# A change to a kernel

A Trainium2 kernel in raw Bass. Each change is traced through the code before it is run; then its result is given, and at the end why.

## The inputs

From the reference program:

~~~python
kernel_name = 'mk_gnn_ffn_d1_gnn_r8_7d8d88'
~~~

The reference program's inputs, by name, type and shape:

~~~text
x: float32 [1250, 512]
src: int32 [40000]
dst: int32 [40000]
L0_gnn_W1: float32 [512, 16]
L0_gnn_b1: float32 [16]
L0_gnn_W2: float32 [16, 512]
L0_gnn_b2: float32 [512]
L0_ffn_Wr: float32 [512, 8]
L0_ffn_br: float32 [8]
L0_ffn_W1: float32 [8, 512, 256]
L0_ffn_b1: float32 [8, 256]
L0_ffn_W2: float32 [8, 256, 512]
L0_ffn_b2: float32 [8, 512]
~~~

## The kernel

This version passes the check below. Parts that the changes do not touch are left out, as marked.

~~~python
import concourse.bass as bass
from concourse import mybir
from contextlib import ExitStack
F32 = mybir.dt.float32
BF16 = mybir.dt.bfloat16
I16 = mybir.dt.int16
I32 = mybir.dt.int32
ALU = mybir.AluOpType
ACT = mybir.ActivationFunctionType
X = mybir.AxisListType.X
N = 1250
D = 512
P = 128
NT = 10
TAIL = N - (NT - 1) * P
NB, EL, KE = 160, 250, 125
NC = 2 * NB
WD = 20
MC = NT * WD
GB, NG = 4, NB // 4
RING = 3
XB = 44
PR = 5
WS = 40
NWS, MS = NT * P // WS, NT * WS
NE, HID = 8, 256
SLOTS = (N - NE) // P + NE
ROW = D + 4
NOBODY = 1 << 20
EPS = 1e-5
GH = 16
G48 = 3 * GH
WC = GH + 8
def program(nc, x, edges, dst, gW1, gb1, gW2, gb2, Wr, br, fW1, fb1, fW2, fb2, out):
    ctx = ExitStack()
    with ctx:
        def sb(name, shape, dt):
            return ctx.enter_context(nc.sbuf_tensor(name, shape, dt))
        def sem(name):
            return ctx.enter_context(nc.semaphore(name))
        routed = nc.dram_tensor("routed", [SLOTS * P, ROW], F32, kind="Internal").ap()
        xt = sb("xt", [P, NT, ROW], F32)
        w1 = sb("w1", [P, NE, 4, HID], F32)
        w2 = sb("w2", [P, NE, 2, D], F32)
        b1t = sb("b1t", [P, 2, NE], F32)
        b2f = sb("b2f", [P, NE, D], F32)
        ct = [sb(f"ct{i}", [P, NT, NT * P], BF16) for i in range(2)]
        oh = sb("oh", [KE, RING, GB, P, 2], BF16)
        mvr = sb("mv", [P, RING * GB * MC * 2], BF16)
        mv = mvr[0:KE, :].rearrange("p (n g k c) -> p n g k c", n=RING, g=GB, k=MC)
        ir2 = sb("ir2", [KE, P, 2], I16)
        im2 = sb("im2", [KE, MC, 2], I16)
        R16 = sb("R16", [KE, NC], I16)
        Q16 = sb("Q16", [KE, NC], I16)
        G16 = sb("G16", [KE, NC], I16)
        D16 = sb("D16", [KE, NC], I16)
        row = sb("row", [1, 2, NB], F32)
        wl = sb("wl", [1, 8], F32)
        baseI = sb("baseI", [1, NB], I32)
        badI = sb("badI", [1, 2], I32)
        vio = sb("vio", [P, NT + 1], F32)
        onesf = sb("onesf", [P, P], F32)
        identf = sb("identf", [P, P], F32)
# ... lines 64 to 68 left out
        w0 = sb("w0", [P, 4, WC], F32)
        wc = sb("wc", [P, 4, WC], F32)
        w2t = sb("w2t", [P, 4, G48 + 1], F32)
# ... lines 72 to 80 left out
        st = sb("st", [P, NT, 6], F32)
        ag = sb("ag", [P, NT, 2], F32)
# ... lines 83 to 97 left out
        xnT = sb("xnT", [P, 2, D], F32)
        xs5 = sb("xs5", [P, SLOTS - 12, ROW], F32)
        def cut(region, n, cursor):
            a = region[:, cursor[0]:cursor[0] + n]
            cursor[0] += n
            return a
# ... lines 104 to 108 left out
        hq = xs5[0:KE, :, :].rearrange("p j c -> p (j c)")[:, 0:NT * NC // 2].bitcast(BF16).rearrange("p (q c) -> p q c", q=NT)
# ... lines 110 to 113 left out
        mm = cut(c1, 4, at)[0:NB // 2, :].rearrange("p (a h) -> p a h", a=2)
        dg = cut(c1, 2 * NB, at)[0:NB // 2, :].rearrange("p (a b h) -> p a b h", a=2, h=2)
# ... lines 116 to 121 left out
        yb = cut(c0, 4 * D, at).rearrange("p (a d) -> p a d", a=4)
        tw = xs5[0:KE, 0, 0:MS].bitcast(I16).rearrange("p (k two) -> p k two", two=2)
        K16 = xs5[0:KE, 1, 0:NC // 2].bitcast(I16)
        mvs = mvr[0:KE, :].rearrange("p (n a k c) -> p n a k c", n=RING, a=2, k=MS)
        def xs(j):
            return xs12[:, j, :] if j < 12 else xs5[:, j - 12, :]
        PS = [ctx.enter_context(nc.psum_tensor(f"ps{i}", [P, 512], F32)) for i in range(8)]
        pH = PS[6][:, 0:NT * WC].rearrange("p (q f) -> p q f", q=NT)
        pCs = PS[6][:, 0:WC]
        pWz = PS[6][0:G48, 0:NE]
        pBz = PS[6][:, NE:2 * NE]
        pX = [PS[0], PS[1], PS[3], PS[7]]
        pZ = PS[7][:, 0:NT * GH].rearrange("p (q f) -> p q f", q=NT)
        pBnd = PS[7][:, 0:2 * NB]
        pOut = PS[7][:, 0:NT]
        pBad = PS[5][0:1, 0:1]
        pDeg = PS[3][:, 0:NT]
        pA = [PS[4], PS[5], PS[2]]
        def window(b):
            return PS[b % PR][:, 0:MC]
        def columns(b):
            return window(b).rearrange("p (q i) -> p q i", q=NT)
        ABLK = [(0, 512), (512, 1024), (1024, 1280)]
        pLg = PS[6][:, 0:NT * NE].rearrange("p (q e) -> p q e", q=NT)
        pRk = PS[7][:, 0:NT * NE].rearrange("p (q e) -> p q e", q=NT)
        pCn = PS[3][:, 0:NE]
        s_edge = sem("s_edge")
        s_x = [sem(f"s_xl{i}") for i in range(4)]
        s_gw = sem("s_gw")
        s_w1 = sem("s_w1")
        s_w2 = sem("s_w2")
        s_it = sem("s_it")
        s_init = sem("s_init")
        s_pad = sem("s_pad")
        s_cst = sem("s_cst")
        s_s48 = sem("s_s48")
        s_pl = sem("s_pl")
        s_dv = sem("s_dv")
        s_dg = sem("s_dg")
        s_bnd = sem("s_bnd")
        s_zc = sem("s_zc")
        s_base = sem("s_base")
        s_hq = sem("s_hq")
        s_bn = sem("s_bn")
        s_ba = sem("s_ba")
        s_nw = sem("s_nw")
        s_cs = sem("s_cs")
        s_w2t = sem("s_w2t")
        s_wc = sem("s_wc")
        s_wz = sem("s_wz")
        s_xr = sem("s_xr")
        s_ve = sem("s_ve")
        s_sq = sem("s_sq")
        s_xp = sem("s_xp")
        s_xe = sem("s_xe")
        s_h = sem("s_h")
        s_xb = sem("s_xb")
# ... lines 179 to 220 left out
        def chain(eng, s):
            n = [0]
            def link(ins):
                n[0] += 1
                ins.then_inc(s, 1)
                eng.wait_ge(s, n[0])
            return link
        def bad(eng, name):
            r = eng.alloc_register(name)
            eng.wait_ge(s_flag, 1)
            eng.load([r], badI[0:1, 0:1])
            return r
        def places(eng, regs, b):
            eng.load(regs, baseI[0:1, b:b + len(regs)])
            return [eng.snap(r, min_val=0, max_val=N - 1) for r in regs]
        @block.sync
        def _(eng):
            eng.dma_start(eI.rearrange("p a c two -> p (a c two)").bitcast(I32), edges.rearrange("p a c -> p (a c)")).then_inc(s_edge, 16)
            eng.dma_start(dI, dst.rearrange("(b e) -> b e", b=NB // 2)).then_inc(s_edge, 16)
            eng.dma_start(w0[:, :, 0:GH], gW1.rearrange("(k p) f -> p k f", p=P)).then_inc(s_gw, 16)
            eng.dma_start(b2g[:, :], gb2.rearrange("(a d) -> a d", a=1).broadcast_to([P, D])).then_inc(s_gw, 16)
            eng.dma_start(b1g[:, :], gb1.rearrange("(a d) -> a d", a=1).broadcast_to([P, GH])).then_inc(s_gw, 16)
            for i in range(3):
                eng.dma_start(w2g[i * GH:(i + 1) * GH, :], gW2).then_inc(s_gw, 16)
            eng.dma_start(w0[:, :, GH:WC], Wr.rearrange("(k p) e -> p k e", p=P)).then_inc(s_gw, 16)
            eng.dma_start(w2g[G48:G48 + 1, :], gb2.rearrange("(a d) -> a d", a=1)).then_inc(s_gw, 16)
            eng.dma_start(brb[:, :], br.rearrange("(a e) -> a e", a=1).broadcast_to([P, NE])).then_inc(s_gw, 16)
            for e in range(NE):
                eng.dma_start(w1[:, e, :, :], fW1[e].rearrange("(k p) h -> p k h", p=P)).then_inc(s_w1, 16)
            for e in range(NE):
                eng.dma_start(w2[:, e, :, :], fW2[e].rearrange("(k p) o -> p k o", p=P)).then_inc(s_w2, 16)
            eng.dma_start(b1t[:, :, :], fb1).then_inc(s_w2, 16)
            eng.dma_start(b2f[:, :, :], fb2.rearrange("(a e) o -> a e o", a=1).broadcast_to([P, NE, D])).then_inc(s_w2, 16)
            eng.wait_ge(s_it, 1)
            for j in range(SLOTS):
                eng.dma_start(routed[j * P:(j + 1) * P, :], initr[:, :]).then_inc(s_init, 16)
            eng.wait_ge(s_scat, 16 * NT)
            for j in range(SLOTS):
                eng.dma_start(xs(j), routed[j * P:(j + 1) * P, :]).then_inc(s_xs[j], 16)
            for i in range(4):
                eng.wait_ge(s_out[i], 16 * len(range(i, SLOTS, 4)))
        @block.gpsimd
        def _(eng):
            eng.memset(identf[:, :], 0.0).then_inc(s_pl, 1)
            eng.memset(onesf[:, :], 1.0).then_inc(s_pl, 1)
            eng.iota(ir2[:, :, :], [[1, P], [0, 2]], base=0, channel_multiplier=0).then_inc(s_cst, 1)
            eng.iota(im2[:, :, :], [[1, MC], [0, 2]], base=0, channel_multiplier=0).then_inc(s_cst, 1)
            eng.wait_ge(s_pl, 2)
            eng.affine_select(out=identf[:, :], in_=identf[:, :], compare_op=ALU.not_equal, fill=1.0,
                              base=0, pattern=[[-1, P]], channel_multiplier=1).then_inc(s_cst, 1)
            eng.memset(ct[0][:, 5:NT, :].rearrange("p q d -> p (q d)").bitcast(F32), 0.0).then_inc(s_zc, 1)
            eng.memset(initr[:, 0:D + 2], 0.0).then_inc(s_pl, 1)
            eng.memset(initr[:, D + 2:ROW].bitcast(I32), NOBODY).then_inc(s_it, 1)
            eng.memset(xt[:, :, D + 3:ROW], 0.0).then_inc(s_pl, 1)
            eng.memset(identb[:, :], 0.0).then_inc(s_pl, 1)
            eng.memset(onesb[:, :], 1.0).then_inc(s_pl, 1)
            eng.memset(zerob[:, :], 0.0).then_inc(s_pl, 1)
            eng.memset(s48[:, :], 0.0).then_inc(s_pl, 1)
            eng.memset(upper[:, :], 1.0).then_inc(s_pl, 1)
            eng.memset(valid[:, :], 1.0).then_inc(s_pl, 1)
            eng.wait_ge(s_pl, 10)
            eng.affine_select(out=identb[:, :], in_=identb[:, :], compare_op=ALU.not_equal, fill=1.0,
                              base=0, pattern=[[-1, P]], channel_multiplier=1).then_inc(s_cst, 1)
            eng.affine_select(out=upper[:, :], in_=upper[:, :], compare_op=ALU.is_gt, fill=0.0,
                              base=0, pattern=[[1, P]], channel_multiplier=-1).then_inc(s_cst, 1)
            eng.iota(iotae[:, :, :], [[0, NT], [1, NE]], base=0, channel_multiplier=0,
                     allow_small_or_imprecise_dtypes=True).then_inc(s_cst, 1)
            eng.iota(k128[:, :, :], [[0, NE], [P, NT]], base=0, channel_multiplier=0,
                     allow_small_or_imprecise_dtypes=True).then_inc(s_cst, 1)
            eng.iota(iotaj[:, :, :], [[1, SLOTS], [0, NE]], base=0, channel_multiplier=0,
                     allow_small_or_imprecise_dtypes=True).then_inc(s_cst, 1)
            eng.iota(xt[:, :, D + 2].bitcast(I32), [[P, NT]], base=0, channel_multiplier=1).then_inc(s_cst, 1)
            for i in range(3):
                eng.affine_select(out=s48[:, :], in_=s48[:, :], compare_op=ALU.not_equal, fill=1.0,
                                  base=-GH * i, pattern=[[-1, GH]], channel_multiplier=1).then_inc(s_s48, 1)
                eng.wait_ge(s_s48, i + 1)
            eng.affine_select(out=valid[:, :], in_=valid[:, :], compare_op=ALU.is_gt, fill=0.0,
                              base=N, pattern=[[-P, NT]], channel_multiplier=-1).then_inc(s_cst, 1)
            eng.wait_ge(s_gw, 16 * 9)
            for q in range(NT):
                eng.wait_ge(s_bn, q + 1)
                eng.wait_ge(s_xp, q + 1)
                eng.tensor_tensor(xt[:, q, 0:D], xt[:, q, 0:D], b2g[:, :], ALU.add).then_inc(s_xb, 1)
            eng.wait_ge(s_init, 16 * SLOTS)
            eng.wait_ge(s_st, 1)
            eng.wait_ge(s_pos, 1)
            for q in range(NT):
                r = N - q * P if q == NT - 1 else P
                eng.indirect_dma_start(
                    out=routed, out_offset=bass.IndirectOffsetOnAxis(ap=posi[0:r, q:q + 1], axis=0),
                    in_=xt[0:r, q, :], in_offset=None).then_inc(s_scat, 16)
            for j in range(SLOTS):
                eng.wait_ge(s_f2, j + 1)
                eng.indirect_dma_start(
                    out=out, out_offset=bass.IndirectOffsetOnAxis(ap=xs(j)[:, D + 2:D + 3].bitcast(I32), axis=0),
                    in_=yb[:, j % 4, :], in_offset=None, bounds_check=N - 1, oob_is_err=False).then_inc(s_out[j % 4], 16)
        @block.scalar
        def _(eng):
            eng.wait_ge(s_pad, 1)
            for i in range(3):
                eng.dma_start(xt[:, 3 * i:3 * i + 3, 0:D],
                              x[3 * i * P:(3 * i + 3) * P, :].rearrange("(q p) d -> p q d", p=P)).then_inc(s_x[i], 16)
            eng.dma_start(xt[0:N - 9 * P, 9, 0:D], x[9 * P:N, :]).then_inc(s_x[3], 16)
            def transposed(n):
                eng.wait_ge(s_xp, n + 1)
                if n >= 2:
                    eng.wait_ge(s_h, n - 1)
                eng.activation(xnT[:, n % 2, :], PS[5][:, :], ACT.Copy).then_inc(s_xe, 1)
            regs = [eng.alloc_register(f"act_b{i}") for i in range(8)]
            eng.wait_ge(s_zc, 2)
            eng.wait_ge(s_base, 1)
            for b in range(NB):
                if b % 8 == 0:
                    base = places(eng, regs, b)
                if b == GB * 5 + 1:
                    eng.wait_ge(s_cs, 2)
                    eng.activation(w2t[:, :, :], PS[5][:, 0:4 * (G48 + 1)].rearrange("p (k f) -> p k f", k=4), ACT.Copy).then_inc(s_w2t, 1)
                if b == GB * 16:
                    eng.wait_ge(s_ve, 1)
                    eng.activation(sm[:, 1, :], sm[:, 0, :], ACT.Sqrt).then_inc(s_sq, 1)
                if (b - XB) % 8 == 5 and 0 <= (b - XB) // 8 < NT:
                    transposed((b - XB) // 8)
                eng.wait_ge(s_blk, b + 1)
                eng.wait_ge(s_ev, b)
                eng.activation(ct[0][:, :, bass.ds(base[b % 8] + 1, WD - 1)], columns(b)[:, :, 1:WD], ACT.Copy).then_inc(s_ev, 1)
            eng.wait_ge(s_ve, 2)
            eng.activation(sm[:, 1, :], sm[:, 0, :], ACT.Sqrt).then_inc(s_sq, 1)
            with eng.If_ne(bad(eng, "act_bad"), 0):
                eng.wait_ge(s_sve, 1)
                eng.activation(sm[:, 1, :], sm[:, 0, :], ACT.Sqrt).then_inc(s_ssq, 1)
            for layer in range(2):
                for i, (a, b) in enumerate(ABLK):
                    eng.wait_ge(s_ag, 3 * layer + i + 1)
                    eng.activation(aggT[0:G48, a:b], pA[i][0:G48, 0:b - a], ACT.Copy).then_inc(s_age, 1)
            eng.wait_ge(s_ve, 3)
            eng.activation(sm[:, 1, :], sm[:, 0, :], ACT.Sqrt).then_inc(s_sq, 1)
            def routed_t(j):
                eng.wait_ge(s_ft, j + 1)
                if j >= 2:
                    eng.wait_ge(s_fh, j - 1)
                eng.activation(xnT[:, j % 2, :], PS[j % 2][:, :], ACT.Copy).then_inc(s_fx, 1)
            def relu(j):
                eng.wait_ge(s_fp, j + 1)
                if j >= 2:
                    eng.wait_ge(s_fy, j - 1)
                for m in range(2):
                    last = eng.activation(hT[:, j % 2, m * P:(m + 1) * P], PS[4 + j % 2][:, m * P:(m + 1) * P],
                                          ACT.Relu, bias=b1t[:, m, ex[j]])
                last.then_inc(s_fr, 1)
# ... lines 370 to 373 left out
            ex = [bass.ds(eng.snap(r, min_val=0, max_val=NE - 1), 1) for r in ereg]
            routed_t(0)
            for j in range(SLOTS + 1):
                if j >= 1:
                    relu(j - 1)
                if j + 1 < SLOTS:
                    routed_t(j + 1)
        @block.tensor
        def _(eng):
            eng.wait_ge(s_cst, 3)
            eng.wait_ge(s_dg, 1)
            eng.matmul(pBnd, onesf[0:NB // 2, :], dg.rearrange("p a b h -> p (a b h)"), start=True, stop=True).then_inc(s_bnd, 1)
            between = {}
            def weights(k):
                if k == 0:
                    eng.wait_ge(s_gw, 16 * 9)
                last = eng.matmul(pCs, onesf[:, :], w0[:, k, :], start=k == 0, stop=k == 3)
                if k == 3:
                    last.then_inc(s_cs, 1)
            def across(k):
                n = G48 + 1
                last = eng.transpose(PS[5][:, k * n:(k + 1) * n], w2g[:, k * P:(k + 1) * P], identf[0:n, 0:n])
                if k == 3:
                    last.then_inc(s_cs, 1)
            def shares(k):
                if k == 0:
                    eng.wait_ge(s_wc, 2)
                if k < 4:
                    eng.matmul(pWz, w2t[:, k, 0:G48], wc[:, k, GH:WC], start=k == 0, stop=k == 3)
                else:
                    last = eng.matmul(pBz, onesf[:, :], wb[:, k - 4, :], start=k == 4, stop=k == 7)
                    if k == 7:
                        last.then_inc(s_wz, 1)
            def turned(n, k):
                if k == 0:
                    if n % 3 == 0:
                        eng.wait_ge(s_x[n // 3], 16)
                    if n == 0:
                        eng.wait_ge(s_w2t, 1)
                        eng.wait_ge(s_pad, 1)
                    eng.wait_ge(s_xe, n)
                last = eng.transpose(PS[5][:, k * P:(k + 1) * P], xt[:, n, k * P:(k + 1) * P], identf[:, :])
                if k == 3:
                    last.then_inc(s_xp, 1)
            def times(n, k):
                if k == 0:
                    if n == 0:
                        eng.wait_ge(s_wc, 4)
                    eng.wait_ge(s_xe, n + 1)
                last = eng.matmul(pH[:, n, :], xnT[:, n % 2, k * P:(k + 1) * P], wc[:, k, :], start=k == 0, stop=k == 3)
                if k == 3:
                    last.then_inc(s_h, 1)
            for k in range(4):
                between[12 + k] = (weights, k)
                between[16 + k] = (across, k)
                for n in range(NT):
                    between[XB + 8 * n + k] = (turned, n, k)
                    between[XB + 8 * (n + 1) + 4 + k] = (times, n, k)
            for k in range(8):
                between[XB - 8 + k] = (shares, k)
            for g in range(NG):
                eng.wait_ge(s_gen, g + 1)
                if g == 0:
                    eng.wait_ge(s_hq, 1)
                for i in range(GB):
                    b = GB * g + i
                    if b >= PR:
                        eng.wait_ge(s_car, b - PR + 1)
                    for c in range(2):
                        last = eng.matmul(window(b), oh[:, g % RING, i, :, c], mv[:, g % RING, i, :, c],
                                          start=c == 0, stop=c == 1)
                    last.then_inc(s_blk, 1)
                    for c in range(2):
                        last = eng.matmul(pOut, oh[:, g % RING, i, :, c], hq[:, :, 2 * b + c],
                                          start=b == 0 and c == 0, stop=b == NB - 1 and c == 1)
                    if i == GB - 1:
                        last.then_inc(s_free, 1)
                    if b in between:
                        between[b][0](*between[b][1:])
            def degrees(cs):
                for k in range(NT):
                    for q in range(NT):
                        for c in cs:
                            last = eng.matmul(pDeg[:, k:k + 1], c[:, q, k * P:(k + 1) * P], onesb[:, 0:1],
                                              start=q == 0 and c is cs[0], stop=q == NT - 1 and c is cs[-1])
                return last
            eng.wait_ge(s_cst, 10)
            eng.wait_ge(s_ev, NB)
            eng.wait_ge(s_car, NB)
            degrees(ct[0:1]).then_inc(s_deg, 1)
            eng.wait_ge(s_vio, 1)
            eng.matmul(pBad, vio[:, NT:NT + 1], onesf[:, 0:1], start=True, stop=True).then_inc(s_bad, 1)
            flag = bad(eng, "pe_bad")
            with eng.If_ne(flag, 0):
                ps = PS[0]
                with eng.Fori(0, NWS) as t:
# ... lines 470 to 478 left out
                    eng.matmul(ps[:, 0:2], zerob[:, :], onesb[:, 0:2], start=False, stop=True,
                               skip_group_check=True).then_inc(s_swin, 1)
                eng.wait_ge(s_sc, 3 * NWS + 1)
                degrees(ct).then_inc(s_sdeg, 1)
            def aggregate(cs):
                for i, (a, b) in enumerate(ABLK):
                    o = pA[i][0:G48, 0:b - a]
                    for q in range(NT):
                        for c in cs:
                            eng.matmul(o, h3[:, q, :], c[:, q, a:b], start=q == 0 and c is cs[0], stop=False)
                    for k in range(a // P, b // P):
                        last = eng.matmul(pA[i][0:G48, k * P - a:(k + 1) * P - a], h3[:, k, :], identb[:, :],
                                          start=False, stop=k == b // P - 1)
                    last.then_inc(s_ag, 1)
# ... lines 493 to 516 left out
            eng.matmul(PS[7][:, 0:NT * NE], onesb[:, :], pre[:, 0, 7:17, :], start=False, stop=True)
            eng.matmul(pCn, onesb[:, :], pre[:, 0, 17, :], start=True, stop=True).then_inc(s_rk, 1)
            def feed(j):
                eng.wait_ge(s_f0, j + 1)
                if j >= 2:
                    eng.wait_ge(s_fx, j - 1)
                for k in range(4):
                    last = eng.transpose(PS[j % 2][:, k * P:(k + 1) * P], xn[:, j % 2, k * P:(k + 1) * P], identf[:, :])
                last.then_inc(s_ft, 1)
            def up(j):
                eng.wait_ge(s_fx, j + 1)
                if j >= 2:
                    eng.wait_ge(s_f1, j - 1)
                for k in range(4):
                    last = eng.matmul(PS[2 + j % 2][:, 0:HID], xnT[:, j % 2, k * P:(k + 1) * P], w1[:, ex[j], k, :],
                                      start=k == 0, stop=k == 3)
                last.then_inc(s_fh, 1)
            def turn(j):
                eng.wait_ge(s_f1, j + 1)
                if j >= 2:
                    eng.wait_ge(s_fr, j - 1)
                for k in range(2):
                    last = eng.transpose(PS[4 + j % 2][:, k * P:(k + 1) * P], hp[:, j % 2, k * P:(k + 1) * P], identf[:, :])
                last.then_inc(s_fp, 1)
            def down(j):
                eng.wait_ge(s_fr, j + 1)
                if j >= 2:
                    eng.wait_ge(s_f2, j - 1)
                for k in range(2):
                    last = eng.matmul(PS[6 + j % 2][:, :], hT[:, j % 2, k * P:(k + 1) * P], w2[:, ex[j], k, :],
                                      start=k == 0, stop=k == 1)
                last.then_inc(s_fy, 1)
# ... lines 549 to 563 left out
                    down(j - 1)
        @block.vector
        def _(eng):
            link = chain(eng, s_dv)
            eng.memset(xt[96:P, NT - 1, 0:D], 0.0).then_inc(s_pad, 1)
            eng.memset(ct[0][:, 0:5, :].rearrange("p q d -> p (q d)").bitcast(F32), 0.0).then_inc(s_zc, 1)
            eng.wait_ge(s_edge, 32)
            sI, tI = eI[:, 0, :, 0], eI[:, 1, :, 0]
            dv = dI.rearrange("p (h e) -> p h e", h=2)
            link(eng.tensor_reduce(mm[:, 0, :], dv, X, ALU.min))
            link(eng.tensor_reduce(mm[:, 1, :], dv, X, ALU.max))
            eng.wait_ge(s_cst, 3)
            shape = [NB // 2, NB // 2, 2]
            for a in range(2):
                ins = eng.tensor_tensor(dg[:, a, :, :], identf[0:NB // 2, 0:NB // 2].unsqueeze(2).to_broadcast(shape),
                                        mm[:, a, :].unsqueeze(1).to_broadcast(shape), ALU.mult)
                if a == 0:
                    link(ins)
                else:
                    ins.then_inc(s_dg, 1)
            link(eng.tensor_scalar(R16[:, :], sI, P - 1, None, ALU.bitwise_and))
            link(eng.tensor_scalar(Q16[:, :], sI, 7, None, ALU.logical_shift_right))
            link(eng.tensor_copy(D16[:, :], tI))
            link(eng.scalar_tensor_tensor(out=G16[:, :], in0=Q16[:, :], scalar=float(WD), in1=D16[:, :],
                                          op0=ALU.mult, op1=ALU.add))
            for q in range(NT):
                last = eng.tensor_scalar(hq[:, q, :], Q16[:, :], q, None, ALU.is_equal)
            last.then_inc(s_hq, 1)
            eng.wait_ge(s_bnd, 1)
            gv = G16[:, :].rearrange("p (b c) -> p b c", c=2)
            link(eng.tensor_tensor(gv, gv, pBnd[0:KE, 0:NB].unsqueeze(2).to_broadcast([KE, NB, 2]), ALU.subtract))
            link(eng.tensor_copy(row[:, :, :], pBnd[0:1, :].rearrange("p (a b) -> p a b", a=2)))
            gap = rt[0:1, :, :, :].rearrange("p a q e -> p (a q e)")
            link(eng.tensor_tensor(gap[:, 0:NB - 1], row[:, 1, 0:NB - 1], row[:, 0, 1:NB], ALU.subtract))
            link(eng.tensor_reduce(wl[:, 0:1], gap[:, 0:NB - 1], X, ALU.max))
            link(eng.tensor_scalar(wl[:, 1:2], wl[:, 0:1], 0.0, None, ALU.is_le))
            eng.tensor_scalar(baseI[:, :], row[:, 0, :], wl[:, 1:2], None, ALU.mult).then_inc(s_base, 1)
            def stats(q):
                link(eng.bn_stats(st[:, q, :], xt[:, q, 0:D]))
                link(eng.bn_aggr(ag[:, q, :], st[:, q, :]))
            def newton(r, n, link):
                v, s, a = sm[:, 0, 0:n], sm[:, 1, 0:n], sm[:, 2, 0:n]
                y = sm[:, 3, 0:n]
                link(eng.reciprocal(y, s))
                link(eng.tensor_tensor(a, y, y, ALU.mult))
                link(eng.tensor_tensor(a, a, v, ALU.mult))
                link(eng.tensor_scalar(a, a, -0.5, 1.5, ALU.mult, ALU.add))
                link(eng.tensor_tensor(r, y, a, ALU.mult))
            v, s, a, y, r = (sm[:, i, :] for i in (0, 1, 2, 3, 4))
            first = [lambda: eng.reciprocal(y, s),
                     lambda: eng.tensor_tensor(a, y, y, ALU.mult),
                     lambda: eng.tensor_tensor(a, a, v, ALU.mult),
                     lambda: eng.tensor_scalar(a, a, -0.5, 1.5, ALU.mult, ALU.add),
                     lambda: eng.tensor_tensor(r, y, a, ALU.mult)]
            regs = [eng.alloc_register(f"dve_b{i}") for i in range(8)]
            base = [None]
            def carry(b):
                if b % 8 == 0:
                    base[0] = places(eng, regs, b)
                eng.wait_ge(s_ev, b + 1)
                eng.wait_ge(s_car, b)
                col = ct[0][:, :, bass.ds(base[0][b % 8], 1)]
                eng.tensor_tensor(col, col, columns(b)[:, :, 0:1], ALU.add).then_inc(s_car, 1)
            def onehot(g, o, w, i2, k, at, n):
                b = GB * g + at
                return eng.tensor_tensor(
                    o[:, g % RING, at:at + n], i2[:, :, :].unsqueeze(1).to_broadcast([KE, n, w, 2]),
                    k[:, 2 * b:2 * (b + n)].rearrange("p (b c) -> p b c", c=2).unsqueeze(2).to_broadcast([KE, n, w, 2]),
                    ALU.is_equal)
            eng.wait_ge(s_pad, 1)
            eng.wait_ge(s_zc, 2)
            eng.wait_ge(s_base, 1)
            for g in range(NG + 2):
                if RING <= g < NG:
                    eng.wait_ge(s_free, g - RING + 1)
                for i, half in enumerate(((oh, P, ir2, R16, 0, 2), (oh, P, ir2, R16, 2, 2),
                                          (mv, MC, im2, G16, 0, 2), (mv, MC, im2, G16, 2, 2))):
                    if g < NG:
                        last = onehot(g, *half)
                        if i == 3:
                            last.then_inc(s_gen, 1)
                    if g >= 2:
                        carry(GB * (g - 2) + i)
                q = g - 3
                if 0 <= q < NT:
                    if q % 3 == 0:
                        eng.wait_ge(s_x[q // 3], 16)
                    eng.bn_stats(st[:, q, :], xt[:, q, 0:D]).then_inc(s_bn, 1)
                if 1 <= q <= NT:
                    eng.wait_ge(s_bn, q)
                    eng.bn_aggr(ag[:, q - 1, :], st[:, q - 1, :]).then_inc(s_ba, 1)
                if q == NT + 1:
                    eng.wait_ge(s_ba, NT)
                    eng.tensor_scalar(sm[:, 0, :], ag[:, :, 1], EPS, None, ALU.add).then_inc(s_ve, 1)
                k = g - 18
                if 0 <= k < len(first):
                    eng.wait_ge(s_sq, 1)
                    eng.wait_ge(s_nw, k)
                    first[k]().then_inc(s_nw, 1)
                if g == 6:
                    eng.wait_ge(s_cs, 1)
                    eng.scalar_tensor_tensor(out=wc[:, :, :], in0=pCs.unsqueeze(1).to_broadcast([P, 4, WC]), scalar=-1.0 / D,
                                             in1=w0[:, :, :], op0=ALU.mult, op1=ALU.add).then_inc(s_wc, 1)
                if g == 7:
                    eng.wait_ge(s_wc, 1)
                    eng.wait_ge(s_w2t, 1)
                    eng.tensor_tensor(wb[:, :, :], wc[:, :, GH:WC], w2t[:, :, G48:G48 + 1].to_broadcast([P, 4, NE]), ALU.mult).then_inc(s_wc, 1)
                if g == 12:
                    eng.wait_ge(s_wz, 1)
                    eng.tensor_copy(wz[:, :], pWz).then_inc(s_wc, 1)
                    eng.tensor_copy(bz[:, :], pBz).then_inc(s_wc, 1)
                if g == 35:
                    eng.wait_ge(s_h, NT)
                    eng.wait_ge(s_wc, 4)
                    eng.tensor_tensor(xr[:, :, :], pH[:, :, GH:WC], bz[:, :].unsqueeze(1).to_broadcast([P, NT, NE]), ALU.add).then_inc(s_xr, 1)
            eng.wait_ge(s_cst, 10)
            eng.wait_ge(s_free, NG)
            link(eng.tensor_scalar(vio[:, 0:NT], pOut, 256.0, None, ALU.is_gt))
            eng.tensor_reduce(vio[:, NT:NT + 1], vio[:, 0:NT], X, ALU.max).then_inc(s_vio, 1)
            link(eng.tensor_tensor(gap[:, 0:NB], row[:, 1, :], row[:, 0, :], ALU.subtract))
            link(eng.tensor_reduce(wl[:, 2:3], gap[:, 0:NB], X, ALU.max))
            link(eng.tensor_scalar(wl[:, 3:4], wl[:, 2:3], float(WD), None, ALU.is_ge))
            link(eng.tensor_tensor(wl[:, 4:5], wl[:, 3:4], wl[:, 1:2], ALU.subtract))
            eng.wait_ge(s_deg, 1)
            eng.tensor_scalar(sm[:, 0, :], pDeg, 1.0, None, ALU.add).then_inc(s_ve, 1)
            eng.wait_ge(s_bad, 1)
            eng.tensor_scalar(badI[:, 0:1], pBad, wl[:, 4:5], 1.0, ALU.add, ALU.add).then_inc(s_flag, 1)
            flag = bad(eng, "dve_bad")
            eng.wait_ge(s_sq, 2)
            dinv = sm[:, 5, :]
            newton(dinv, NT, link)
            with eng.If_ne(flag, 0):
                slink = chain(eng, s_sk)
                slink(eng.scalar_tensor_tensor(out=K16, in0=D16[:, :], scalar=float(NT), in1=Q16[:, :],
                                               op0=ALU.mult, op1=ALU.add))
                slink(eng.tensor_copy(tw[:, 0:MC, :], im2[:, :, :]))
# ... lines 700 to 702 left out
                with eng.Fori(0, NWS) as t:
# ... lines 704 to 712 left out
                    eng.wait_ge(s_sgen, eng.snap(t * (NC // 4) + NC // 4))
                    eng.tensor_scalar(tw[:, :, :], tw[:, :, :], float(MS), None, ALU.add).then_inc(s_sc, 1)
                    eng.wait_ge(s_swin, t + 1)
                    p = PS[0][:, 0:MS].rearrange("p (i q) -> p q i", q=NT)
                    to = bass.ds(t * WS, WS)
                    eng.tensor_copy(ct[0][:, :, to], p).then_inc(s_sc, 1)
                    eng.wait_ge(s_sc, eng.snap(t * 3 + 3))
                    eng.tensor_tensor(ct[1][:, :, to], p, ct[0][:, :, to], ALU.subtract).then_inc(s_sc, 1)
                eng.wait_ge(s_sdeg, 1)
                eng.tensor_scalar(sm[:, 0, :], pDeg, 1.0, None, ALU.add).then_inc(s_sve, 1)
                eng.wait_ge(s_ssq, 1)
                newton(dinv, NT, slink)
            db = dinv.unsqueeze(2).to_broadcast([P, NT, GH])
            def split(a):
                link(eng.tensor_copy(h3[:, :, 0:GH], a))
                link(eng.tensor_tensor(gsm[:, 1], a, h3[:, :, 0:GH], ALU.subtract))
                link(eng.tensor_copy(h3[:, :, GH:2 * GH], gsm[:, 1]))
                eng.tensor_tensor(h3[:, :, 2 * GH:G48], gsm[:, 1], h3[:, :, GH:2 * GH], ALU.subtract).then_inc(s_h3, 1)
            link(eng.tensor_tensor(sm[:, 3, :], dinv, sm[:, 4, :], ALU.mult))
            link(eng.tensor_tensor(gsm[:, 0], pH[:, :, 0:GH], sm[:, 3, :].unsqueeze(2).to_broadcast([P, NT, GH]), ALU.mult))
# ... lines 733 to 739 left out
            for q in range(NT + 2):
                if q < NT:
                    eng.wait_ge(s_o, q + 1)
                    eng.scalar_tensor_tensor(out=xt[:, q, 0:D], in0=pX[q % 4][:, :], scalar=dinv[:, q:q + 1],
                                             in1=xt[:, q, 0:D], op0=ALU.mult, op1=ALU.add).then_inc(s_x1, 1)
                if 1 <= q <= NT:
                    eng.wait_ge(s_x1, q)
                    eng.bn_stats(st[:, q - 1, :], xt[:, q - 1, 0:D]).then_inc(s_bn, 1)
                if q >= 2:
                    eng.wait_ge(s_bn, NT + q - 1)
                    eng.bn_aggr(ag[:, q - 2, :], st[:, q - 2, :]).then_inc(s_ba, 1)
            eng.wait_ge(s_ba, 2 * NT)
            eng.tensor_scalar(sm[:, 0, :], ag[:, :, 1], EPS, None, ALU.add).then_inc(s_ve, 1)
            eng.wait_ge(s_lg, 1)
            eng.wait_ge(s_xr, 1)
# ... lines 755 to 762 left out
            eng.scalar_tensor_tensor(out=xt[:, :, D + 1], in0=ag[:, :, 0], scalar=-1.0, in1=rstd,
                                     op0=ALU.mult, op1=ALU.mult).then_inc(s_st, 1)
            link(eng.tensor_tensor(rt[:, 4], rt[:, 5], rstd.unsqueeze(2).to_broadcast([P, NT, NE]), ALU.mult))
            link(eng.tensor_tensor(rt[:, 0], rt[:, 4], brb[:, :].unsqueeze(1).to_broadcast([P, NT, NE]), ALU.add))
# ... lines 767 to 775 left out
            for i, s in enumerate((1, 2, 4, 8)):
# ... lines 777 to 779 left out
                else:
                    ins.then_inc(s_oho, 1)
            eng.wait_ge(s_rk, 1)
            link(eng.tensor_tensor(cmp_, pCn.unsqueeze(2).to_broadcast([P, NE, NT]), k128[:, :, :], ALU.is_gt))
# ... lines 784 to 800 left out
            def ready(j):
                eng.wait_ge(s_xs[j], 16)
                if j >= 2:
                    eng.wait_ge(s_ft, j - 1)
                eng.tensor_scalar(xn[:, j % 2, :], xs(j)[:, 0:D], xs(j)[:, D:D + 1], xs(j)[:, D + 1:D + 2],
                                  ALU.mult, ALU.add).then_inc(s_f0, 1)
            def hidden(j):
                eng.wait_ge(s_fh, j + 1)
                if j >= 2:
                    eng.wait_ge(s_fp, j - 1)
                eng.tensor_copy(hp[:, j % 2, :], PS[2 + j % 2][:, 0:HID]).then_inc(s_f1, 1)
            def final(j):
                eng.wait_ge(s_fy, j + 1)
                if j >= 4:
                    eng.wait_ge(s_out[j % 4], 16 * (j // 4))
                y = yb[:, j % 4, :]
                link(eng.tensor_tensor(y, PS[6 + j % 2][:, :], b2f[:, ex[j], :], ALU.add))
                eng.tensor_tensor(y, y, xs(j)[:, 0:D], ALU.add).then_inc(s_f2, 1)
            eng.wait_ge(s_w2, 16 * (NE + 2))
            ready(0)
# ... lines 821 to 828 left out
_INS = ["x", "src", "dst", "L0_gnn_W1", "L0_gnn_b1", "L0_gnn_W2", "L0_gnn_b2", "L0_ffn_Wr", "L0_ffn_br",
        "L0_ffn_W1", "L0_ffn_b1", "L0_ffn_W2", "L0_ffn_b2"]
def kernel(**inputs):
# ... lines 832 to 837 left out
    for name in _INS:
# ... lines 839 to 845 left out
        args.append(nc.dram_tensor(f"in_{name}", a.shape, _mybir.dt.from_np(a.dtype), kind="ExternalInput").ap())
    args.append(nc.dram_tensor("out_0", (N, D), F32, kind="ExternalOutput").ap())
# ... lines 848 to 851 left out
~~~

## The check

Each version is built for the chip and then run in the instruction-level simulator with its race detector on. The run must end, and the outputs must be finite and agree with the reference within bounds. A version can fail by a data race, a semaphore race, a deadlock, NaN or inf, wrong values, a read of memory that it has not written, or a refusal by the build. The simulator fills memory that was never written with NaN and refuses most reads of bytes that still belong to an earlier tile.

## Change 1, to the kernel above

~~~diff
--- before.py
+++ after.py
@@ -19,7 +19,9 @@
 MC = NT * WD
 GB, NG = 4, NB // 4
 RING = 3
-XB = 44
+XE = 2
+XB = 16
+LAG = 6
 PR = 5
 WS = 40
 NWS, MS = NT * P // WS, NT * WS
@@ -139,6 +141,8 @@
         pA = [PS[4], PS[5], PS[2]]
         def window(b):
             return PS[b % PR][:, 0:MC]
+        def turning(n):
+            return PS[3 + n] if n < XE else PS[5]
         def columns(b):
             return window(b).rearrange("p (q i) -> p q i", q=NT)
         ABLK = [(0, 512), (512, 1024), (1024, 1280)]
@@ -157,6 +161,8 @@
         s_s48 = sem("s_s48")
         s_pl = sem("s_pl")
         s_dv = sem("s_dv")
+        s_key = sem("s_key")
+        s_pl2 = sem("s_pl2")
         s_dg = sem("s_dg")
         s_bnd = sem("s_bnd")
         s_zc = sem("s_zc")
@@ -245,6 +251,8 @@
             eng.dma_start(w0[:, :, GH:WC], Wr.rearrange("(k p) e -> p k e", p=P)).then_inc(s_gw, 16)
             eng.dma_start(w2g[G48:G48 + 1, :], gb2.rearrange("(a d) -> a d", a=1)).then_inc(s_gw, 16)
             eng.dma_start(brb[:, :], br.rearrange("(a e) -> a e", a=1).broadcast_to([P, NE])).then_inc(s_gw, 16)
+            for i in range(4):
+                eng.wait_ge(s_x[i], 16)
             for e in range(NE):
                 eng.dma_start(w1[:, e, :, :], fW1[e].rearrange("(k p) h -> p k h", p=P)).then_inc(s_w1, 16)
             for e in range(NE):
@@ -316,7 +324,6 @@
                     in_=yb[:, j % 4, :], in_offset=None, bounds_check=N - 1, oob_is_err=False).then_inc(s_out[j % 4], 16)
         @block.scalar
         def _(eng):
-            eng.wait_ge(s_pad, 1)
             for i in range(3):
                 eng.dma_start(xt[:, 3 * i:3 * i + 3, 0:D],
                               x[3 * i * P:(3 * i + 3) * P, :].rearrange("(q p) d -> p q d", p=P)).then_inc(s_x[i], 16)
@@ -325,21 +332,22 @@
                 eng.wait_ge(s_xp, n + 1)
                 if n >= 2:
                     eng.wait_ge(s_h, n - 1)
-                eng.activation(xnT[:, n % 2, :], PS[5][:, :], ACT.Copy).then_inc(s_xe, 1)
+                eng.activation(xnT[:, n % 2, :], turning(n)[:, :], ACT.Copy).then_inc(s_xe, 1)
+            eng.wait_ge(s_cs, 2)
+            eng.activation(w2t[:, :, :], PS[5][:, 0:4 * (G48 + 1)].rearrange("p (k f) -> p k f", k=4), ACT.Copy).then_inc(s_w2t, 1)
+            for n in range(XE):
+                transposed(n)
             regs = [eng.alloc_register(f"act_b{i}") for i in range(8)]
             eng.wait_ge(s_zc, 2)
             eng.wait_ge(s_base, 1)
             for b in range(NB):
                 if b % 8 == 0:
                     base = places(eng, regs, b)
-                if b == GB * 5 + 1:
-                    eng.wait_ge(s_cs, 2)
-                    eng.activation(w2t[:, :, :], PS[5][:, 0:4 * (G48 + 1)].rearrange("p (k f) -> p k f", k=4), ACT.Copy).then_inc(s_w2t, 1)
                 if b == GB * 16:
                     eng.wait_ge(s_ve, 1)
                     eng.activation(sm[:, 1, :], sm[:, 0, :], ACT.Sqrt).then_inc(s_sq, 1)
-                if (b - XB) % 8 == 5 and 0 <= (b - XB) // 8 < NT:
-                    transposed((b - XB) // 8)
+                if (b - XB) % 8 == 5 and XE <= (b - XB) // 8 + XE < NT:
+                    transposed((b - XB) // 8 + XE)
                 eng.wait_ge(s_blk, b + 1)
                 eng.wait_ge(s_ev, b)
                 eng.activation(ct[0][:, :, bass.ds(base[b % 8] + 1, WD - 1)], columns(b)[:, :, 1:WD], ACT.Copy).then_inc(s_ev, 1)
@@ -380,9 +388,6 @@
                     routed_t(j + 1)
         @block.tensor
         def _(eng):
-            eng.wait_ge(s_cst, 3)
-            eng.wait_ge(s_dg, 1)
-            eng.matmul(pBnd, onesf[0:NB // 2, :], dg.rearrange("p a b h -> p (a b h)"), start=True, stop=True).then_inc(s_bnd, 1)
             between = {}
             def weights(k):
                 if k == 0:
@@ -408,11 +413,13 @@
                 if k == 0:
                     if n % 3 == 0:
                         eng.wait_ge(s_x[n // 3], 16)
-                    if n == 0:
+                    if n == NT - 1:
+                        eng.wait_ge(s_pad, 1)
+                    if n == XE:
                         eng.wait_ge(s_w2t, 1)
-                        eng.wait_ge(s_pad, 1)
-                    eng.wait_ge(s_xe, n)
-                last = eng.transpose(PS[5][:, k * P:(k + 1) * P], xt[:, n, k * P:(k + 1) * P], identf[:, :])
+                    if n >= XE:
+                        eng.wait_ge(s_xe, n)
+                last = eng.transpose(turning(n)[:, k * P:(k + 1) * P], xt[:, n, k * P:(k + 1) * P], identf[:, :])
                 if k == 3:
                     last.then_inc(s_xp, 1)
             def times(n, k):
@@ -423,14 +430,23 @@
                 last = eng.matmul(pH[:, n, :], xnT[:, n % 2, k * P:(k + 1) * P], wc[:, k, :], start=k == 0, stop=k == 3)
                 if k == 3:
                     last.then_inc(s_h, 1)
+            eng.wait_ge(s_cst, 3)
             for k in range(4):
-                between[12 + k] = (weights, k)
-                between[16 + k] = (across, k)
+                weights(k)
+            for k in range(4):
+                across(k)
+            eng.wait_ge(s_dg, 1)
+            eng.matmul(pBnd, onesf[0:NB // 2, :], dg.rearrange("p a b h -> p (a b h)"), start=True, stop=True).then_inc(s_bnd, 1)
+            for n in range(XE):
+                for k in range(4):
+                    turned(n, k)
+            for k in range(8):
+                between[5 + k] = (shares, k)
+            for k in range(4):
                 for n in range(NT):
-                    between[XB + 8 * n + k] = (turned, n, k)
-                    between[XB + 8 * (n + 1) + 4 + k] = (times, n, k)
-            for k in range(8):
-                between[XB - 8 + k] = (shares, k)
+                    if n >= XE:
+                        between[XB + 8 * (n - XE) + k] = (turned, n, k)
+                    between[XB + 8 * (n + 1 - XE) + 4 + k] = (times, n, k)
             for g in range(NG):
                 eng.wait_ge(s_gen, g + 1)
                 if g == 0:
@@ -439,6 +455,8 @@
                     b = GB * g + i
                     if b >= PR:
                         eng.wait_ge(s_car, b - PR + 1)
+                    elif b >= 3:
+                        eng.wait_ge(s_xe, b - 2)
                     for c in range(2):
                         last = eng.matmul(window(b), oh[:, g % RING, i, :, c], mv[:, g % RING, i, :, c],
                                           start=c == 0, stop=c == 1)
@@ -570,37 +588,37 @@
             eng.wait_ge(s_edge, 32)
             sI, tI = eI[:, 0, :, 0], eI[:, 1, :, 0]
             dv = dI.rearrange("p (h e) -> p h e", h=2)
-            link(eng.tensor_reduce(mm[:, 0, :], dv, X, ALU.min))
-            link(eng.tensor_reduce(mm[:, 1, :], dv, X, ALU.max))
+            eng.tensor_reduce(mm[:, 0, :], dv, X, ALU.min).then_inc(s_key, 1)
+            eng.tensor_reduce(mm[:, 1, :], dv, X, ALU.max).then_inc(s_key, 1)
+            eng.tensor_scalar(Q16[:, :], sI, 7, None, ALU.logical_shift_right).then_inc(s_key, 1)
+            eng.tensor_copy(D16[:, :], tI).then_inc(s_key, 1)
+            eng.wait_ge(s_key, 2)
             eng.wait_ge(s_cst, 3)
             shape = [NB // 2, NB // 2, 2]
             for a in range(2):
-                ins = eng.tensor_tensor(dg[:, a, :, :], identf[0:NB // 2, 0:NB // 2].unsqueeze(2).to_broadcast(shape),
-                                        mm[:, a, :].unsqueeze(1).to_broadcast(shape), ALU.mult)
-                if a == 0:
-                    link(ins)
-                else:
-                    ins.then_inc(s_dg, 1)
-            link(eng.tensor_scalar(R16[:, :], sI, P - 1, None, ALU.bitwise_and))
-            link(eng.tensor_scalar(Q16[:, :], sI, 7, None, ALU.logical_shift_right))
-            link(eng.tensor_copy(D16[:, :], tI))
-            link(eng.scalar_tensor_tensor(out=G16[:, :], in0=Q16[:, :], scalar=float(WD), in1=D16[:, :],
-                                          op0=ALU.mult, op1=ALU.add))
-            for q in range(NT):
-                last = eng.tensor_scalar(hq[:, q, :], Q16[:, :], q, None, ALU.is_equal)
-            last.then_inc(s_hq, 1)
+                last = eng.tensor_tensor(dg[:, a, :, :], identf[0:NB // 2, 0:NB // 2].unsqueeze(2).to_broadcast(shape),
+                                         mm[:, a, :].unsqueeze(1).to_broadcast(shape), ALU.mult)
+            last.then_inc(s_dg, 1)
+            eng.wait_ge(s_key, 4)
+            eng.scalar_tensor_tensor(out=G16[:, :], in0=Q16[:, :], scalar=float(WD), in1=D16[:, :],
+                                     op0=ALU.mult, op1=ALU.add).then_inc(s_key, 1)
+            eng.tensor_scalar(R16[:, :], sI, P - 1, None, ALU.bitwise_and).then_inc(s_key, 1)
+            eng.wait_ge(s_cs, 1)
+            eng.scalar_tensor_tensor(out=wc[:, :, :], in0=pCs.unsqueeze(1).to_broadcast([P, 4, WC]), scalar=-1.0 / D,
+                                     in1=w0[:, :, :], op0=ALU.mult, op1=ALU.add).then_inc(s_wc, 1)
+            eng.wait_ge(s_key, 6)
             eng.wait_ge(s_bnd, 1)
             gv = G16[:, :].rearrange("p (b c) -> p b c", c=2)
-            link(eng.tensor_tensor(gv, gv, pBnd[0:KE, 0:NB].unsqueeze(2).to_broadcast([KE, NB, 2]), ALU.subtract))
-            link(eng.tensor_copy(row[:, :, :], pBnd[0:1, :].rearrange("p (a b) -> p a b", a=2)))
+            eng.tensor_tensor(gv, gv, pBnd[0:KE, 0:NB].unsqueeze(2).to_broadcast([KE, NB, 2]), ALU.subtract).then_inc(s_key, 1)
+            eng.tensor_copy(row[:, :, :], pBnd[0:1, :].rearrange("p (a b) -> p a b", a=2)).then_inc(s_key, 1)
+            eng.wait_ge(s_key, 8)
             gap = rt[0:1, :, :, :].rearrange("p a q e -> p (a q e)")
-            link(eng.tensor_tensor(gap[:, 0:NB - 1], row[:, 1, 0:NB - 1], row[:, 0, 1:NB], ALU.subtract))
-            link(eng.tensor_reduce(wl[:, 0:1], gap[:, 0:NB - 1], X, ALU.max))
-            link(eng.tensor_scalar(wl[:, 1:2], wl[:, 0:1], 0.0, None, ALU.is_le))
-            eng.tensor_scalar(baseI[:, :], row[:, 0, :], wl[:, 1:2], None, ALU.mult).then_inc(s_base, 1)
-            def stats(q):
-                link(eng.bn_stats(st[:, q, :], xt[:, q, 0:D]))
-                link(eng.bn_aggr(ag[:, q, :], st[:, q, :]))
+            def where(k):
+                eng.wait_ge(s_pl2, k)
+                (lambda: eng.tensor_tensor(gap[:, 0:NB - 1], row[:, 1, 0:NB - 1], row[:, 0, 1:NB], ALU.subtract).then_inc(s_pl2, 1),
+                 lambda: eng.tensor_reduce(wl[:, 0:1], gap[:, 0:NB - 1], X, ALU.max).then_inc(s_pl2, 1),
+                 lambda: eng.tensor_scalar(wl[:, 1:2], wl[:, 0:1], 0.0, None, ALU.is_le).then_inc(s_pl2, 1),
+                 lambda: eng.tensor_scalar(baseI[:, :], row[:, 0, :], wl[:, 1:2], None, ALU.mult).then_inc(s_base, 1))[k]()
             def newton(r, n, link):
                 v, s, a = sm[:, 0, 0:n], sm[:, 1, 0:n], sm[:, 2, 0:n]
                 y = sm[:, 3, 0:n]
@@ -632,7 +650,6 @@
                     ALU.is_equal)
             eng.wait_ge(s_pad, 1)
             eng.wait_ge(s_zc, 2)
-            eng.wait_ge(s_base, 1)
             for g in range(NG + 2):
                 if RING <= g < NG:
                     eng.wait_ge(s_free, g - RING + 1)
@@ -642,8 +659,14 @@
                         last = onehot(g, *half)
                         if i == 3:
                             last.then_inc(s_gen, 1)
-                    if g >= 2:
-                        carry(GB * (g - 2) + i)
+                    if g == 0:
+                        where(i)
+                    if 0 <= GB * g + i - LAG < NB:
+                        carry(GB * g + i - LAG)
+                if g == 0:
+                    for q in range(NT):
+                        last = eng.tensor_scalar(hq[:, q, :], Q16[:, :], q, None, ALU.is_equal)
+                    last.then_inc(s_hq, 1)
                 q = g - 3
                 if 0 <= q < NT:
                     if q % 3 == 0:
@@ -660,15 +683,11 @@
                     eng.wait_ge(s_sq, 1)
                     eng.wait_ge(s_nw, k)
                     first[k]().then_inc(s_nw, 1)
-                if g == 6:
-                    eng.wait_ge(s_cs, 1)
-                    eng.scalar_tensor_tensor(out=wc[:, :, :], in0=pCs.unsqueeze(1).to_broadcast([P, 4, WC]), scalar=-1.0 / D,
-                                             in1=w0[:, :, :], op0=ALU.mult, op1=ALU.add).then_inc(s_wc, 1)
-                if g == 7:
+                if g == 1:
                     eng.wait_ge(s_wc, 1)
                     eng.wait_ge(s_w2t, 1)
                     eng.tensor_tensor(wb[:, :, :], wc[:, :, GH:WC], w2t[:, :, G48:G48 + 1].to_broadcast([P, 4, NE]), ALU.mult).then_inc(s_wc, 1)
-                if g == 12:
+                if g == 4:
                     eng.wait_ge(s_wz, 1)
                     eng.tensor_copy(wz[:, :], pWz).then_inc(s_wc, 1)
                     eng.tensor_copy(bz[:, :], pBz).then_inc(s_wc, 1)
~~~

### Trace

1. The hunks in the diff's order.
- Constants: `XE = 2`, `XB` 44 to 16, `LAG = 6`.
- `turning(n)`: PS[3] and PS[4] for n = 0, 1, PS[5] after that.
- New semaphores `s_key` and `s_pl2`.
- sync: waits on `s_x[0..3]` before the w1 loads.
- scalar: `eng.wait_ge(s_pad, 1)` ahead of the x loads is removed.
- scalar: the w2t copy and `transposed(0)`, `transposed(1)` move ahead of the block loop; later transposes shift by XE.
- tensor: the pBnd matmul moves behind `weights` and `across`; `turned` gets new waits, with `s_pad` only at n = 9.
- tensor: `between` is rebuilt: shares at 5+k, turned from 16, times at `XB + 8 * (n + 1 - XE) + 4 + k`.
- tensor: blocks 3 and 4 wait on `s_xe`.
- vector: the preamble is counted on `s_key`, `wc` is made early, and `where(k)` runs inside g = 0.
- vector: carries lag by 6 slots, hq is built at the end of g = 0, wb at g = 1, wz and bz at g = 4.

2. sync's new waits. `s_x[i]` comes from scalar's four loads, which now wait on nothing, and all `s_gw` loads are issued before the new wait. There is no cycle, and w1 is only delayed.

3. The removed pad wait. Is anything left that orders the pad memset and the last x load? Vector's first instruction is `eng.memset(xt[96:P, NT - 1, 0:D], 0.0).then_inc(s_pad, 1)`: partitions 96 to 127, q = 9, columns 0 to 511. Scalar's fourth load is `eng.dma_start(xt[0:N - 9 * P, 9, 0:D], x[9*P:N, :])`. Here 1250 - 1152 = 98, so it writes partitions 0 to 97 at the same q and columns. The two overlap on partitions 96 and 97, 512 fp32 each, which are the real rows 1248 and 1249.

4. Orders that might cover step 3. Scalar reaches the load with no wait before it. The memset waits on nothing. The new `if n == NT - 1: eng.wait_ge(s_pad, 1)` stands on tensor and orders only a reader after the memset. `s_x[3]` likewise orders readers after the load. Neither orders the two writes. The Trainium skill's overview says that engines run independently and synchronise only through semaphores, so start time does not order them. This is an unordered write against a write, on every schedule; if the memset landed last, two rows would become zero.

5. Early tensor work and its banks. `weights` writes PS[6] after `s_gw` 144; `across` writes PS[5]; pBnd writes PS[7]. `turned(0)` and `turned(1)` write PS[3] and PS[4]. Would block 3 or 4 overwrite them before scalar copies them? `elif b >= 3: eng.wait_ge(s_xe, b - 2)` gives 1 for b = 3 and 2 for b = 4, so each copy is done. `turned(2)` uses PS[5] and waits on `s_w2t` and on `s_xe` 2. These close.

6. Reads of pBnd against pOut in PS[7]. Vector reads pBnd in the two instructions that bring `s_key` to 8 and waits for 8 before it builds any onehot. The first pOut matmul follows `s_gen` 1, so it comes after those reads.

7. Vector preamble. mm min and max and Q16 and D16 raise `s_key` to 4. dg follows wait 2, G16 follows wait 4, and the in-place subtract follows wait 6. Both dg halves precede one increment on the same in-order engine; the second carries it, and the first half is covered only by that order. The VectorE queue is described as strict FIFO, so this is not a finding. `where(0)` follows wait 8, and `where(k)` waits on `s_pl2` k, so `s_base` comes after `wl[:, 1:2]`.

8. The carry schedule. Slot 4g + i does carry(4g + i - 6): g = 1, i = 2 does carry(0), and g = 4, i = 3 does carry(13). The last slot is 167, which would be carry(161), excluded by `< NB`; carry(159) is at slot 165. The window wait `s_car` b - 4 is met in time, and group 0's `s_gen` precedes carry(0). By itself the lag closes.

9. The `between` keys by hand. shares: 5 to 12, so shares(7) is key 12. times with n = 0: 16 + 8·(-1) + 4 + k = 12 + k, keys 12 to 15. times(1) is 20 to 23, turned(2) is 16 to 19, turned(3) is 24 to 27. Key 12 is assigned twice; the times loop stands later, so `(times, 0, 0)` replaces `(shares, 7)`.

10. What the loss does. `s_wz` is incremented in `shares` only `if k == 7`, and no other increment is printed. Vector at g = 4 waits `eng.wait_ge(s_wz, 1)` before the two copies that bring `s_wc` to 4. `times(0, 0)` after block 12 waits on `s_wc` 4. Tensor therefore stops at block 12.

11. Does vector reach that wait at all? Within g = 4, carry(13) comes first and needs `s_ev` 14, hence block 13, which stands behind `times(0, 0)`. So vector stops at carry(13) while tensor waits for vector's g = 4 copies. The cycle is closed even apart from the lost shares(7), and it is certain.

12. Scalar and the rest. Scalar's early w2t copy needs `s_cs` 2, raised before anything that waits on scalar. hq is finished at the end of g = 0, and tensor's `s_hq` wait finds it there. The later phases behind omitted lines are not judged.

13. Weighing. Two faults are certain: the unordered writes of partitions 96 and 97 in xt, at the very start, and the cycle between tensor at block 12 and vector at carry(13). The memset and the x load both run before the first blocks, so a race detector meets the overlapping writes before the engines come to rest. The forecast is a data race first, with a deadlock behind it should the overlap not be reported at the access.

Verdict before the run: it fails with a data race (chance of passing: 2 in 100).

### Result

The version failed with a data race.

~~~text
RaceCondition: Single-core race (core 0)
WRITE(xt) without proper synchronization with prior op WRITE(xt) which is DVE instruction #1, but this WRITE is only synchronized with DVE instructions through #0. The current op is SDMA packets on HWDGE queue of Activation (qActDynamicHW) engines 0,1,2,3,4,5,6,7,8,9,10,11,12,13 (#3 on engine 0).
Prior Instruction I-4963 : DVE Memset out=[dt.float32@xt_set+500004:[[5160, 32], [1, 512]]] mode=Const constant=0  update:S[s_pad]++1
Current Instruction I-304 : ACT DMACopy out=[dt.float32@xt_set+4644:[[5160, 98], [1, 512]]] in=[dt.float32@in_x_set+589824:[[512, 98], [1, 512]]] queue=qActDynamicHW mode=Copy oob_is_err=True cce_op=AluOpType.bypass single_packet=False ant_dge_precooked=True  update:S[s_xl3]+=16
~~~

## Trying a fix

Steps 3 and 4 found it: DVE memset #1 and `s_xl3`'s 98-partition load (offset 4644) are unordered on `xt`. The fourth load alone needs `s_pad`. Removing vector's `s_base` wait likewise exposes `places`; restore it there. Steps 9 to 11's cycle is also mended.

~~~diff
--- before.py
+++ after.py
@@ -328,4 +328,5 @@
                 eng.dma_start(xt[:, 3 * i:3 * i + 3, 0:D],
                               x[3 * i * P:(3 * i + 3) * P, :].rearrange("(q p) d -> p q d", p=P)).then_inc(s_x[i], 16)
+            eng.wait_ge(s_pad, 1)
             eng.dma_start(xt[0:N - 9 * P, 9, 0:D], x[9 * P:N, :]).then_inc(s_x[3], 16)
             def transposed(n):
@@ -442,5 +443,5 @@
                     turned(n, k)
             for k in range(8):
-                between[5 + k] = (shares, k)
+                between[4 + k] = (shares, k)
             for k in range(4):
                 for n in range(NT):
@@ -638,4 +639,5 @@
             def carry(b):
                 if b % 8 == 0:
+                    eng.wait_ge(s_base, 1)
                     base[0] = places(eng, regs, b)
                 eng.wait_ge(s_ev, b + 1)
@@ -688,5 +690,5 @@
                     eng.wait_ge(s_w2t, 1)
                     eng.tensor_tensor(wb[:, :, :], wc[:, :, GH:WC], w2t[:, :, G48:G48 + 1].to_broadcast([P, 4, NE]), ALU.mult).then_inc(s_wc, 1)
-                if g == 4:
+                if g == 3:
                     eng.wait_ge(s_wz, 1)
                     eng.tensor_copy(wz[:, :], pWz).then_inc(s_wc, 1)
~~~

`s_pad` orders the memset before the overlapping load, and `s_base` orders `baseI` before `places`. Shares take keys 4 to 11. At `g == 3` vector has needed only block 9 for carry(9), then waits for `shares(7)` after block 11, which needs `s_car` 7; so `s_wc` 4 arrives before `times(0, 0)` must proceed at block 12. The remaining risk is memory shared through left-out lines, so passing is likely but not certain. Chance of passing: 77 in 100.

The patched version passed the check.

The run confirms that the four hunks together pass, though the patched version was not run on a chip. No run tested the `s_base`, shares or `g == 3` hunks alone. The patch cures the fault and gives up one overlap: the fourth x load waits for the memset, while the other three keep their early start. The `s_base` wait is repeated at every eighth block; one wait before carry(0) would do.

## Why change 1 failed

The deciding rule, from the Trainium skill's overview, is that engines run in parallel and only semaphores order them. In the earlier kernel `eng.wait_ge(s_pad, 1)` stood before all the x loads and protected these rows.

The trace rightly shows a second fault behind it: a wait cannot be met if the step that would raise its semaphore stands, through another engine, behind that same wait. The first result did not reach it, and the patched version removes it.

A chip could be harmed: if the memset landed last, rows 1248 and 1249 would become zero. The DMA's latency makes that order unlikely (not run), but no line forbids it.

The trace in hindsight. The forecast was right, and steps 3 and 4 decided it; their counts of 96, 98 and two shared partitions hold.

Step 8 is false where it says "By itself the lag closes". With vector's `s_base` wait gone, carry(0) loads `baseI` in `places` after `where(3)` with no wait on `s_base` between; its `s_ev` wait comes after the load. The patched version adds that wait, but no run showed this fault by itself.

Steps 9 to 11 recount correctly, and moving the shares alone would not have been enough: carry(13) at g = 4 would still need block 13, behind `times(0, 0)`.

To carry over. When a wait is moved from a writer to a reader, check whether the two writers it separated write any of the same bytes; when a semaphore wait is dropped on the engine that makes the value, check that engine's later reads of the value, register loads included.
